# A change to a kernel

A Trainium2 kernel in raw Bass. Each change is traced through the code before it is run; then its result is given, and at the end why.

## The inputs

From the reference program:

~~~python
kernel_name = 'mk_decoder_preln_d1_seqx_r4_022de9'
~~~

The reference program's inputs, by name, type and shape:

~~~text
x: float32 [4, 512, 1024]
ctx_4096: float32 [4, 64, 1024]
mask_SxS2_bk0: bool [512, 64]
L0_attn_ln_w: float32 [1024]
L0_attn_ln_b: float32 [1024]
L0_attn_Wq: float32 [1024, 1024]
L0_attn_Wk: float32 [256, 1024]
L0_attn_Wv: float32 [256, 1024]
L0_attn_Wo: float32 [1024, 1024]
L0_xattn_w_q: float32 [1024, 1024]
L0_xattn_w_k: float32 [256, 1024]
L0_xattn_w_v: float32 [256, 1024]
L0_xattn_w_out: float32 [1024, 1024]
L0_ffn_route_w: float32 [8, 1024]
L0_ffn_A: float32 [8, 16, 1024]
L0_ffn_Bw: float32 [8, 1024, 16]
~~~

## The kernel

This version passes the check below. Parts that the changes do not touch are left out, as marked.

~~~python
from contextlib import ExitStack
import concourse.bass as bass
from concourse import mybir
F32 = mybir.dt.float32
F16 = mybir.dt.float16
BF16 = mybir.dt.bfloat16
I32 = mybir.dt.int32
U8 = mybir.dt.uint8
ACT = mybir.ActivationFunctionType
ALU = mybir.AluOpType
AX = mybir.AxisListType
P = 128
B, S, D = 4, 512, 1024
C = 64
H, G, DH = 32, 8, 32
R = H // G
E, LR = 8, 16
NT = S // P
KC = D // P
KV = G * DH
NQKV = D + 2 * KV
NR = G + H
EPS = 1e-5
QB = 127.0
MAGIC = 1.5 * 2.0**23
SHRINK = 1.0 / 64
MASKED = -3.3895313892515355e38
RSQRT_SEED = float(0x5F3759DF)
T_USES = NT + 4 * G + NT
MX_USES = NT * H + 2 * NT
S_USES = 3 * NT + NT * H
S_RING = 3
S_COUNT = [len(range(s, S_USES, S_RING)) for s in range(S_RING)]
POOL_CHUNKS = 2
class Chain:
    def __init__(self, eng, sem, base=0):
        self.eng, self.sem, self.base, self.n = eng, sem, base, 0
    def link(self, ins):
        self.n += 1
        ins.then_inc(self.sem, 1)
        self.eng.wait_ge(self.sem, self.base + self.n)
def bc(ap, axis, n):
    a = ap.unsqueeze(axis)
    shape = list(a.shape)
    shape[axis] = n
    return a.broadcast_to(shape)
def rsqrt(eng, ch, out, v, tmp, iters=3):
# ... lines 48 to 53 left out
PIECE = 8192
PIECES_K = KV * D // 16 // PIECE
PIECES_O = D * D // 16 // PIECE
def tile_stats(eng, ch, mean_var, parts, tile, held):
    eng.bn_stats(parts[:, 0:6], tile[:, 0:S])
    ch.link(eng.bn_stats(parts[:, 6:12], tile[:, S:D]))
    eng.memset(held, 0.0)
    ch.link(eng.bn_aggr(mean_var, parts))
DVE_LINKS_A = 79
LOTS = (("keys", KV, 0), ("values", KV, D + KV), ("queries", D, KV), ("output", D, None))
def round_weights(nc, wqT, wkT, wvT, woT, wk_lanes, wo_lanes, Wt, Wo, wm, cst):
    ctx = ExitStack()
    with ctx:
        def sb(name, shape, dt):
            return ctx.enter_context(nc.sbuf_tensor("w_" + name, shape, dt))
        def sem(name):
            return ctx.enter_context(nc.semaphore("w_" + name))
# ... lines 71 to 76 left out
        psW = [ctx.enter_context(nc.psum_tensor(f"psW{n}", [P, 1], F32)) for n in range(4)]
# ... lines 78 to 89 left out
        def _(sp):
            for n, src in enumerate((wkT, wvT, wqT, woT)):
                sp.dma_start(raw[n][:], src.rearrange("(k p) n -> p k n", p=P)).then_inc(raw_in[n], 16)
        @block.gpsimd
        def _(pool):
            pool.wait_ge(lanes_clear, 1)
            for i in range(PIECES_K + PIECES_O):
                src, j = (wk_lanes, i) if i < PIECES_K else (wo_lanes, i - PIECES_K)
                if i >= 2:
                    pool.wait_ge(piece_summed, i - 1)
                pool.dma_start(lanes[0:P:8, i % 2, 1:], src[:, j * PIECE:(j + 1) * PIECE]).then_inc(lanes_in[i % 2], 16)
        @block.tensor
        def _(pe):
            pe.wait_ge(fixed, 2)
            for n in range(4):
                if n == 0:
                    pe.wait_ge(piece_summed, PIECES_K)
                elif n < 3:
                    pe.wait_ge(summed, n)
                else:
                    pe.wait_ge(piece_summed, PIECES_K + PIECES_O)
                pe.matmul(psW[n][:], ones[:], wsum[:, n:n + 1], start=True, stop=True).then_inc(totalled, 1)
# ... lines 112 to 165 left out
def phase_a(nc, x, ln_w, ln_b, cos, sin, ident, x1, Wt, Wo, cst):
    ctx = ExitStack()
    with ctx:
        def sb(name, shape, dt):
            return ctx.enter_context(nc.sbuf_tensor("a_" + name, shape, dt))
        def pb(name, shape, dt=F32):
            return ctx.enter_context(nc.psum_tensor("a_" + name, shape, dt))
        def sem(name):
            return ctx.enter_context(nc.semaphore("a_" + name))
# ... lines 175 to 186 left out
        qs = sb("qs", [P, 2, NQKV], F32)
        rot = sb("rot", [P, NR * DH], F32)
        rot2 = sb("rot2", [P, NR * DH], F32)
        heads = sb("heads", [P, NT, NR, 3 * DH], F16)
        st = sb("st", [P, 2, 1 + R, S], F16)
        Vs = sb("Vs", [P, NT, G, 2 * DH + 1], F16)
        att = sb("att", [P, NT, D], F32)
        pt = sb("pt", [P, 2, NT, S], F32)
        lo = sb("lo", [P, 2, NT, S], F16)
# ... lines 196 to 207 left out
        nm = sb("nm", [P, 2, NT, R], F32)
        nml = sb("nml", [P, 2, NT, R, 2], F16)
        ms = sb("ms", [2 * R, 2, S], F16)
        rc = sb("rc", [P, 2, NT], F32)
        pt_hi = pt[:].bitcast(BF16).rearrange("p h c (q e) -> p h c q e", e=2)[:, :, :, :, 1]
        psT = [pb(f"psT{i}", [P, 2 * S], F16) for i in range(2)]
        psM = [pb(f"psM{i}", [P, S]) for i in range(2)]
        psS = [pb(f"psS{i}", [P, S]) for i in range(S_RING)]
        psO = pb("psO", [P, S])
        O = psO[:, 0:2 * NT * (DH + 1)].rearrange("p (h t c) -> p h t c", h=2, t=NT)
        ident_in = sem("ident_in")
        ident_cast = sem("ident_cast")
        consts = sem("consts")
# ... lines 221 to 228 left out
        t_full, t_free = sem("t_full"), sem("t_free")
        m_full, m_free = sem("m_full"), sem("m_free")
        s_full = [sem(f"s_full{i}") for i in range(S_RING)]
        s_free = [sem(f"s_free{i}") for i in range(S_RING)]
# ... lines 233 to 238 left out
        max_row = [sem(f"max_row{i}") for i in range(2)]
        lo_dve, lo_pool = sem("lo_dve"), sem("lo_pool")
        pv_done = sem("pv_done")
        o_free = sem("o_free")
# ... lines 243 to 246 left out
        x1_out = [sem(f"x1_out{t}") for t in range(NT)]
        dve_links = sem("dve_links")
        block = ctx.enter_context(nc.Block())
        def t_act(t):
            return t
        def t_group(g, n):
            return NT + 4 * g + n
        def t_out(t):
            return NT + 4 * G + t
        def s_proj(t, n):
            return 3 * t + n
        def s_score(h, c):
            return 3 * NT + NT * h + c
        @block.sync
        def _(sp):
            sp.dma_start(id32[:], ident).then_inc(ident_in, 16)
            sp.dma_start(cs[:], cos.rearrange("(t p) d -> p t d", p=P)).then_inc(consts, 16)
            sp.dma_start(sn[:], sin.rearrange("(t p) d -> p t d", p=P)).then_inc(consts, 16)
            sp.dma_start(lnw[:], ln_w.partition_broadcast(P)).then_inc(consts, 16)
            sp.dma_start(lnb[:], ln_b.partition_broadcast(P)).then_inc(consts, 16)
            with sp.Fori(0, B) as b:
                for t in range(NT):
                    sp.wait_ge(x1_out[t], 16 * b + 16)
                    sp.dma_start(xt[:, t, :], x[bass.ds(b, 1), t * P:(t + 1) * P, :].rearrange("o p n -> (o p) n")).then_inc(x_in[t], 16)
                for g in range(G):
                    sp.wait_ge(t_free, 2 + b * T_USES + t_group(g, 3) + 1)
                    for r in range(R):
                        sp.dma_start(st[96:98, g % 2, 1 + r, :], ms[2 * r:2 * r + 2, g % 2, :]).then_inc(max_row[g % 2], 16)
                for t in range(NT):
                    sp.wait_ge(x1_ready, b * NT + t + 1)
                    sp.dma_start(x1[bass.ds(b, 1), t * P:(t + 1) * P, :].rearrange("o p n -> (o p) n"), xt[:, t, :]).then_inc(x1_out[t], 16)
            for t in range(NT):
                sp.wait_ge(x1_out[t], 16 * B + 16)
        @block.tensor
        def _(pe):
            pe.wait_ge(ident_cast, 1)
            with pe.Fori(0, B) as b:
                def t_bank(use):
                    pe.wait_ge(t_free, b * T_USES + use + 1)
                    return psT[use % 2]
                def m_bank(use):
                    pe.wait_ge(m_free, b * MX_USES + use + 1)
                    return psM[use % 2]
                def s_bank(use):
                    s = use % S_RING
                    pe.wait_ge(s_free[s], b * S_COUNT[s] + use // S_RING + 1)
                    return psS[s]
                def transpose_act(t):
                    pe.wait_ge(q_int, b * NT + t + 1)
                    bank = t_bank(t_act(t))
                    for k in range(KC):
                        mm = pe.transpose(bank[:, k * P:(k + 1) * P], qi[:, t % 2, k * P:(k + 1) * P], id16[:])
                    mm.then_inc(t_full, 1)
                def project(t):
                    pe.wait_ge(t_free, b * T_USES + 2 + t_act(t) + 1)
                    for n in range(3):
                        bank = s_bank(s_proj(t, n))
                        for k in range(KC):
                            mm = pe.matmul(bank[:], aT[:, k, t * P:(t + 1) * P], Wt[:, k, n * S:(n + 1) * S],
                                           start=(k == 0), stop=(k == KC - 1))
                        mm.then_inc(s_full[s_proj(t, n) % S_RING], 1)
                def stack(g, n):
                    if g == 0 and n == 0:
                        pe.wait_ge(heads_hi, b * 2 * NT + 2 * NT)
                        pe.wait_ge(heads_lo, b * 3 * NT + 3 * NT)
                    bank = t_bank(t_group(g, n))
                    lot = ([g, G + R * g], [G + R * g + 1, G + R * g + 2], [G + R * g + 3])[n]
                    for i, h in enumerate(lot):
                        for t in range(NT):
                            mm = pe.transpose(bank[0:96, i * S + t * P:i * S + (t + 1) * P], heads[:, t, h, :], id16[:])
                    mm.then_inc(t_full, 1)
                def rows(g, r):
                    pe.wait_ge(t_free, b * T_USES + 2 + t_group(g, (r + 1) // 2) + 1)
                    for t in range(NT):
                        use = NT * (R * g + r) + t
                        bank = m_bank(use)
                        pe.matmul(bank[:], st[0:96, g % 2, 1 + r, t * P:(t + 1) * P], st[0:96, g % 2, 0, :],
                                  start=True, stop=True).then_inc(m_full, 1)
                def max_rows(g):
                    pe.wait_ge(max_ready, b * G + g + 1)
                    bank = t_bank(t_group(g, 3))
                    for t in range(NT):
                        mm = pe.transpose(bank[0:2 * R, t * P:(t + 1) * P],
                                          nml[:, g % 2, t, :, :].rearrange("p r a -> p (r a)"), id16[:])
                    mm.then_inc(t_full, 1)
                def scores(g, r):
                    if r == 0:
                        pe.wait_ge(max_row[g % 2], b * 16 * R * (G // 2) + 16 * R * (g // 2 + 1))
                    for c in range(NT):
                        use = s_score(R * g + r, c)
                        bank = s_bank(use)
                        pe.matmul(bank[:], st[0:98, g % 2, 0, c * P:(c + 1) * P], st[0:98, g % 2, 1 + r, :],
                                  start=True, stop=True).then_inc(s_full[use % S_RING], 1)
                def weigh(h):
                    g = h // R
                    pe.wait_ge(lo_dve, b * H + h + 1)
                    pe.wait_ge(lo_pool, b * H + h + 1)
                    if h % 2 == 0:
                        pe.wait_ge(o_free, b * (H // 2) + h // 2 + 1)
                    for t in range(NT):
                        q = slice(t * P, (t + 1) * P)
                        for c in range(NT):
                            pe.matmul(O[:, h % 2, t, :], pt_hi[:, h % 2, c, q], Vs[:, c, g, 0:DH + 1],
                                      start=(c == 0), stop=False)
                            pe.matmul(O[:, h % 2, t, 0:DH], pt_hi[:, h % 2, c, q], Vs[:, c, g, DH + 1:2 * DH + 1],
                                      start=False, stop=False)
                            mm = pe.matmul(O[:, h % 2, t, :], lo[:, h % 2, c, q], Vs[:, c, g, 0:DH + 1],
                                           start=False, stop=(c == NT - 1))
                    mm.then_inc(pv_done, 1)
                transpose_act(0)
                for t in range(NT):
                    project(t)
                    if t + 1 < NT:
                        transpose_act(t + 1)
                for n in range(3):
                    stack(0, n)
                for r in range(R):
                    rows(0, r)
                max_rows(0)
                for g in range(G):
                    ahead = g + 1 < G
                    for r in range(R):
                        scores(g, r)
                        if ahead and r == 0:
                            for n in range(3):
                                stack(g + 1, n)
                            rows(g + 1, 0)
                        if ahead and r == 1:
                            rows(g + 1, 1)
                            rows(g + 1, 2)
                        if ahead and r == 2:
                            rows(g + 1, 3)
                            max_rows(g + 1)
                        if R * g + r > 0:
                            weigh(R * g + r - 1)
                weigh(H - 1)
                for t in range(NT):
                    pe.wait_ge(o_int, b * NT + t + 1)
                    bank = t_bank(t_out(t))
                    for k in range(KC):
                        mm = pe.transpose(bank[:, k * P:(k + 1) * P], qi[:, t % 2, k * P:(k + 1) * P], id16[:])
                    mm.then_inc(t_full, 1)
                    pe.wait_ge(t_free, b * T_USES + 2 + t_out(t) + 1)
                    for n in range(2):
                        bank = m_bank(NT * H + 2 * t + n)
                        for k in range(KC):
                            mm = pe.matmul(bank[:], oT[:, t % 2, k, :], Wo[:, k, n * S:(n + 1) * S],
                                           start=(k == 0), stop=(k == KC - 1))
                        mm.then_inc(m_full, 1)
        @block.scalar
        def _(act):
            act.wait_ge(fixed, 1)
            with act.Fori(0, B) as b:
                def t_take(use):
                    act.wait_ge(t_full, b * T_USES + use + 1)
                    return psT[use % 2]
                def s_take(use):
                    s = use % S_RING
                    act.wait_ge(s_full[s], b * S_COUNT[s] + use // S_RING + 1)
                    return psS[s], s_free[s]
                def normalise(t):
# ... lines 408 to 429 left out
                def split_heads(t):
# ... lines 431 to 437 left out
                    act.activation(heads[:, t, 0:G, 0:2 * DH].rearrange("p h (a d) -> p h a d", a=2),
                                   bc(k_, 2, 2), ACT.Copy).then_inc(heads_hi, 1)
                    act.activation(heads[:, t, G:NR, :].rearrange("p h (a d) -> p h a d", a=3)[:, :, 0:3:2, :],
                                   bc(q_, 2, 2), ACT.Copy).then_inc(heads_hi, 1)
                def lay_stack(g, n):
                    bank = t_take(t_group(g, n))
                    first, num = ((0, 2), (2, 2), (4, 1))[n]
                    act.activation(st[0:96, g % 2, first:first + num, :].rearrange("p a q -> p (a q)"),
                                   bank[0:96, 0:num * S], ACT.Copy).then_inc(t_free, 1)
                def lay_max(g):
                    bank = t_take(t_group(g, 3))
                    act.activation(ms[:, g % 2, :], bank[0:2 * R, 0:S], ACT.Copy).then_inc(t_free, 1)
                def exps(g, r):
                    h = R * g + r
                    if h >= 2:
                        act.wait_ge(pv_done, b * H + h - 1)
                    for c in range(NT):
                        bank, free = s_take(s_score(h, c))
                        act.activation(pt[:, h % 2, c, :], bank[:], ACT.Exp, scale=cst[:, 0:1]).then_inc(free, 1)
                for t in range(2):
                    normalise(t)
                to_integers(0)
# ... lines 460 to 466 left out
                    if t + 1 < NT:
                        lay_act(t + 1)
                    split_heads(t)
                for n in range(3):
                    lay_stack(0, n)
                lay_max(0)
                for g in range(G):
                    ahead = g + 1 < G
                    for r in range(R):
                        exps(g, r)
                        if ahead and r == 0:
                            for n in range(3):
                                lay_stack(g + 1, n)
                        if ahead and r == 2:
                            lay_max(g + 1)
                act.wait_ge(o_scale, b + 1)
                for t in range(NT):
                    if t >= 2:
# ... lines 485 to 492 left out
        def _(pool):
            with pool.Fori(0, B) as b:
                def scale_ln(t):
                    pool.wait_ge(xhat, b * NT + t + 1)
                    if t == 0:
                        pool.wait_ge(consts, 64)
                    pool.tensor_tensor(y[:, t % 2, :], y[:, t % 2, :], lnw[:], ALU.mult).then_inc(xw, 1)
                def rotate(t):
                    for n in range(3):
                        use = s_proj(t, n)
                        pool.wait_ge(s_free[use % S_RING], b * S_COUNT[use % S_RING] + use // S_RING + 2)
                    if t >= 1:
                        pool.wait_ge(heads_hi, b * 2 * NT + 2 * t)
                        pool.wait_ge(heads_lo, b * 3 * NT + 3 * t)
                    pool.tensor_tensor(rot[:].rearrange("p (h d) -> p h d", d=DH),
                                       qs[:, t % 2, 0:NR * DH].rearrange("p (h d) -> p h d", d=DH),
                                       bc(cs[:, t, :], 1, NR), ALU.mult).then_inc(rot_cos, 1)
                scale_ln(0)
                scale_ln(1)
                for t in range(NT):
                    if t + 2 < NT:
                        scale_ln(t + 2)
                    rotate(t)
                for h in range(H):
                    for c in range(POOL_CHUNKS):
                        use = s_score(h, c)
                        pool.wait_ge(s_free[use % S_RING], b * S_COUNT[use % S_RING] + use // S_RING + 2)
                        ins = pool.tensor_tensor(lo[:, h % 2, c, :], pt[:, h % 2, c, :], pt_hi[:, h % 2, c, :], ALU.subtract)
                    ins.then_inc(lo_pool, 1)
        @block.vector
        def _(dve):
            dve.memset(magic[:], MAGIC).then_inc(fixed, 1)
            for t in range(NT):
                dve.memset(held[:, 1 + t:2 + t], 0.0).then_inc(x1_out[t], 16)
            dve.memset(Vs[:, :, :, DH:DH + 1], 1.0).then_inc(t_free, 2)
            dve.memset(st[96:98, :, 0, :], 1.0).then_inc(m_free, 2)
            dve.memset(rc[:], 0.0).then_inc(o_free, 1)
            dve.memset(am[:], 0.0).then_inc(s_free[0], 1)
            dve.memset(oam[:], 0.0).then_inc(s_free[1], 1)
            dve.memset(osx[:], 0.0).then_inc(s_free[2], 1)
            dve.wait_ge(ident_in, 16)
            dve.tensor_copy(id16[:], id32[:]).then_inc(ident_cast, 1)
            dve.wait_ge(consts, 64)
            with dve.Fori(0, B) as b:
                ch = Chain(dve, dve_links, b * DVE_LINKS_A)
                def m_take(use):
                    dve.wait_ge(m_full, b * MX_USES + use + 1)
                    return psM[use % 2]
# ... lines 541 to 547 left out
                def shift_ln(t):
                    dve.wait_ge(xw, b * NT + t + 1)
                    ch.link(dve.tensor_tensor(y[:, t % 2, :], y[:, t % 2, :], lnb[:], ALU.add))
                    ch.link(dve.tensor_reduce(am[:, t:t + 1], y[:, t % 2, :], AX.X, ALU.max, apply_absolute_value=True))
                    ch.link(dve.tensor_scalar(am[:, t:t + 1], am[:, t:t + 1], EPS, None, ALU.max))
                    ch.link(dve.tensor_scalar(sx[:, t:t + 1], am[:, t:t + 1], SHRINK / QB, None, ALU.mult))
                    ch.link(dve.reciprocal(sq[:, t:t + 1], am[:, t:t + 1]))
                    dve.tensor_scalar(sq[:, t:t + 1], sq[:, t:t + 1], QB, None, ALU.mult).then_inc(tok_scale, 1)
                def quantise(t):
                    dve.wait_ge(q_magic, b * NT + t + 1)
                    if t >= 2:
                        dve.wait_ge(t_full, b * T_USES + t_act(t - 2) + 1)
                    dve.tensor_scalar(qi[:, t % 2, :], y[:, t % 2, :], MAGIC, QB, ALU.subtract, ALU.min).then_inc(q_int, 1)
                def rotate(t):
# ... lines 562 to 572 left out
                    dve.tensor_tensor(Vs[:, t, :, DH + 1:], qs[:, t % 2, D + KV:NQKV].rearrange("p (g d) -> p g d", g=G),
                                      Vs[:, t, :, 0:DH], ALU.subtract).then_inc(heads_lo, 1)
                    dve.wait_ge(heads_hi, b * 2 * NT + 2 * t + 1)
                    r_ = rot[:].rearrange("p (h d) -> p h d", d=DH)
                    dve.tensor_tensor(heads[:, t, 0:G, 2 * DH:], r_[:, 0:G, :], heads[:, t, 0:G, 0:DH],
                                      ALU.subtract).then_inc(heads_lo, 1)
                    dve.wait_ge(heads_hi, b * 2 * NT + 2 * t + 2)
                    dve.tensor_tensor(heads[:, t, G:, DH:2 * DH], r_[:, G:, :], heads[:, t, G:, 0:DH],
                                      ALU.subtract).then_inc(heads_lo, 1)
                def maxima(g, r):
                    for t in range(NT):
                        use = NT * (R * g + r) + t
                        bank = m_take(use)
                        dve.tensor_reduce(nm[:, g % 2, t, r:r + 1], bank[:], AX.X, ALU.max, negate=True).then_inc(m_free, 1)
                def split_max(g):
                    dve.wait_ge(m_free, 2 + b * MX_USES + NT * R * (g + 1))
                    ch.link(dve.tensor_copy(nml[:, g % 2, :, :, 0], nm[:, g % 2, :, :]))
                    dve.tensor_tensor(nml[:, g % 2, :, :, 1], nm[:, g % 2, :, :], nml[:, g % 2, :, :, 0],
                                      ALU.subtract).then_inc(max_ready, 1)
                def low(h):
                    for c in range(POOL_CHUNKS, NT):
                        use = s_score(h, c)
                        dve.wait_ge(s_free[use % S_RING], b * S_COUNT[use % S_RING] + use // S_RING + 2)
                        ins = dve.tensor_tensor(lo[:, h % 2, c, :], pt[:, h % 2, c, :], pt_hi[:, h % 2, c, :], ALU.subtract)
                    ins.then_inc(lo_dve, 1)
                def divide(pair):
                    dve.wait_ge(pv_done, b * H + 2 * pair + 2)
                    ch.link(dve.reciprocal(rc[:], O[:, :, :, DH]))
                    dve.tensor_tensor(att[:, :, 2 * pair * DH:2 * (pair + 1) * DH].rearrange("p t (h d) -> p h t d", d=DH),
                                      O[:, :, :, 0:DH], bc(rc[:], 3, DH), ALU.mult).then_inc(o_free, 1)
                shift_ln(0)
                quantise(0)
                for t in range(NT):
                    if t + 1 < NT:
                        shift_ln(t + 1)
                        quantise(t + 1)
                    rotate(t)
                for r in range(R):
                    maxima(0, r)
                split_max(0)
                for g in range(G):
                    ahead = g + 1 < G
                    for r in range(R):
                        h = R * g + r
                        if ahead and r == 0:
                            maxima(g + 1, 0)
                        if ahead and r == 1:
                            maxima(g + 1, 1)
                            maxima(g + 1, 2)
                        if ahead and r == 2:
                            maxima(g + 1, 3)
                            split_max(g + 1)
                        low(h)
                        if h % 2 == 0 and h > 0:
                            divide(h // 2 - 1)
                divide(H // 2 - 1)
                dve.wait_ge(o_free, 1 + (b + 1) * (H // 2))
                ch.link(dve.tensor_reduce(oam[:], att[:], AX.X, ALU.max, apply_absolute_value=True))
                ch.link(dve.tensor_scalar(oam[:], oam[:], cst[:, 1:2], EPS, ALU.mult, ALU.max))
                ch.link(dve.reciprocal(osq[:], oam[:]))
                ch.link(dve.tensor_scalar(osx[:], oam[:], cst[:, 3:4], None, ALU.mult))
                dve.tensor_scalar(osq[:], osq[:], cst[:, 2:3], None, ALU.mult).then_inc(o_scale, 1)
                for t in range(NT):
                    dve.wait_ge(o_magic, b * NT + t + 1)
                    dve.wait_ge(t_full, b * T_USES + (t_out(t - 2) if t >= 2 else t_act(NT - 2 + t)) + 1)
                    dve.tensor_scalar(qi[:, t % 2, :], y[:, t % 2, :], MAGIC, QB, ALU.subtract, ALU.min).then_inc(o_int, 1)
                for t in range(NT):
# ... lines 640 to 647 left out
UP = 64.0
GP = G // 2
HC = KC // 2
NH = 2 * R
NE = E * LR
Q_USES = 2 + G + NT
W_USES = 4 * NT
X_USES = 2 * NT + GP * NT + 2 * NT + 2 * NT + NT
SPLITS = (("wq", KC * D), ("wout", KC * D), ("wk", KC * KV), ("wv", KC * KV), ("ra", KC * (NE + E)), ("bw", D))
DVE_LINKS_B = 102
def split_weights(nc, sources, parts):
    ctx = ExitStack()
    with ctx:
        raw = {n: ctx.enter_context(nc.sbuf_tensor("s_raw_" + n, [P, cols], F32)) for n, cols in SPLITS}
        raw_in = {n: ctx.enter_context(nc.semaphore("s_raw_in_" + n)) for n, _ in SPLITS}
        high = ctx.enter_context(nc.semaphore("s_high"))
        block = ctx.enter_context(nc.Block())
        @block.sync
        def _(sp):
            for n, cols in SPLITS:
                src = sources[n]
                k = src.shape[0] // P
                sp.dma_start(raw[n][:].rearrange("p (k n) -> p k n", k=k),
                             src.rearrange("(k p) n -> p k n", p=P)).then_inc(raw_in[n], 16)
        @block.scalar
        def _(act):
            for n, cols in SPLITS:
                act.wait_ge(raw_in[n], 16)
                act.activation(parts[n][0], raw[n][:], ACT.Copy, scale=UP).then_inc(high, 1)
        @block.vector
        def _(dve):
            for i, (n, cols) in enumerate(SPLITS):
                dve.wait_ge(high, i + 1)
                dve.scalar_tensor_tensor(parts[n][1], raw[n][:], UP, parts[n][0], ALU.mult, ALU.subtract)
def phase_b(nc, x1, ctxT, mask, ident, out, parts):
    ctx = ExitStack()
    with ctx:
        def sb(name, shape, dt):
            return ctx.enter_context(nc.sbuf_tensor("b_" + name, shape, dt))
        def pb(name, shape, dt=F32):
            return ctx.enter_context(nc.psum_tensor("b_" + name, shape, dt))
        def sem(name):
            return ctx.enter_context(nc.semaphore("b_" + name))
        def cols(name, k):
            return [p.rearrange("p (k n) -> p k n", k=k) for p in parts[name]]
# ... lines 693 to 701 left out
        att = sb("att", [P, NT, D], F32)
# ... lines 703 to 722 left out
        rc = sb("rc", [P, 4, 2], F32)
# ... lines 724 to 732 left out
        O = psV[:, 0:4 * 2 * (DH + 1)].rearrange("p (a h c) -> p a h c", a=4, h=2)
# ... lines 734 to 830 left out
                def scores(u):
                    gp, t = divmod(u, NT)
                    if t == 0:
                        pe.wait_ge(q_free, b * Q_USES + 2 + q_heads(2 * gp + 1) + 1)
                    pe.wait_ge(c_free, b * GP * NT + u + 1)
                    pe.matmul(psC[:], idb[:], bc(mb[:, t, :], 1, NH), start=True, stop=False)
                    for i in range(2):
                        g = 2 * gp + i
                        q = [p[:, g, t * P:(t + 1) * P] for p in qT]
                        mm = products(psC[:, R * i:R * i + R, :], three(q, [p[:, g] for p in kB]), first=False, last=(i == 1))
                    mm.then_inc(c_full, 1)
# ... lines 842 to 848 left out
                def weigh(u):
                    gp, t = divmod(u, NT)
                    pe.wait_ge(x_free, b * X_USES + 2 + x_p(u) + 1)
                    pe.wait_ge(v_free, b * GP * NT + u + 1)
                    for j in range(4):
                        g = 2 * gp + j // 2
                        mm = products(O[:, j, :, :], three([p[:, u % 2, j, :] for p in pT], [p[:, g] for p in vB]))
                    mm.then_inc(v_full, 1)
# ... lines 857 to 1016 left out
                def low(use, pair_key, src_cols=None, view=None):
                    hi, lo = pair_key
                    dve.wait_ge(x_hi, b * X_USES + use + 1)
                    bank = psX[use % 2]
                    src = bank[:] if src_cols is None else bank[:, 0:src_cols]
                    if view is not None:
                        src = src.rearrange("p (k q) -> p k q", k=view)
                    dve.tensor_tensor(lo, src, hi, ALU.subtract).then_inc(x_free, 1)
# ... lines 1025 to 1045 left out
                def divide(u):
                    gp, t = divmod(u, NT)
                    dve.wait_ge(v_full, b * GP * NT + u + 1)
                    ch.link(dve.reciprocal(rc[:], O[:, :, :, DH]))
                    dve.tensor_tensor(att[:, t, gp * NH * DH:(gp + 1) * NH * DH].rearrange("p (a h d) -> p a h d", a=4, h=2),
                                      O[:, :, :, 0:DH], bc(rc[:], 3, DH), ALU.mult).then_inc(v_free, 1)
# ... lines 1052 to 1128 left out
def build(nc, x, wqT, wkT, wvT, woT, wk_lanes, wo_lanes, ln_w, ln_b, cos, sin, ident, ctxT, mask, xwq, xwk, xwv, xwout, ra, bw, out):
    x1 = nc.dram_tensor("x1", (B, S, D), F32, kind="Internal").ap()
    with (
        nc.sbuf_tensor("Wt", [P, KC, NQKV], F16) as Wt,
        nc.sbuf_tensor("Wo", [P, KC, D], F16) as Wo,
        nc.sbuf_tensor("wm", [P, 4], F32) as wm,
        nc.sbuf_tensor("cst", [P, 4], F32) as cst,
# ... lines 1136 to 1139 left out
    with ctx:
        parts = {n: [ctx.enter_context(nc.sbuf_tensor(f"{n}_{p}", [P, cols], F16))[:] for p in ("hi", "lo")]
# ... lines 1142 to 1144 left out
def kernel(x, ctx_4096, mask_SxS2_bk0, L0_attn_ln_w, L0_attn_ln_b, L0_attn_Wq, L0_attn_Wk, L0_attn_Wv, L0_attn_Wo,
# ... lines 1146 to 1177 left out
    aps = {n: nc.dram_tensor(n, a.shape, mybir.dt.from_np(a.dtype), kind="ExternalInput").ap() for n, a in arrays.items()}
    out = nc.dram_tensor("out", (B, S, D), mybir.dt.float32, kind="ExternalOutput").ap()
# ... lines 1180 to 1183 left out
~~~

## The check

Each version is built for the chip and then run in the instruction-level simulator with its race detector on. The run must end, and the outputs must be finite and agree with the reference within bounds. A version can fail by a data race, a semaphore race, a deadlock, NaN or inf, wrong values, a read of memory that it has not written, or a refusal by the build. The simulator fills memory that was never written with NaN and refuses most reads of bytes that still belong to an earlier tile. The race detector takes semaphore waits and drains, with what follows from them, as order. Queue order serves between TensorE's matmuls and transposes, except in the row-tile case below; on another engine it does not order a compute instruction's write after an earlier compute instruction's read, whatever the distance. It also counts as data races, when nothing orders them, two engines on one PSUM bank and 32-partition quadrant, reads included; two matmuls from different row tiles of one tiling mode into one bank and quadrant; and two Pool instructions in which different Q7 cores both read or both write the same 16 partitions, the cores being counted from each operand's start partition. A wait on an engine's compute instruction covers its earlier compute instructions. Most reads of SBUF or PSUM bytes last written under another tensor's name are refused, padding included.

## Change 1, to the kernel above

~~~diff
--- before.py
+++ after.py
@@ -59,7 +59,13 @@
     ch.link(eng.bn_stats(parts[:, 6:12], tile[:, S:D]))
     eng.memset(held, 0.0)
     ch.link(eng.bn_aggr(mean_var, parts))
-DVE_LINKS_A = 79
+STEPS = NT * H
+PER_G = NT * R
+EARLY = PER_G + 6
+STACK_AT = {2: 0, 4: 1, 6: 2}
+MAX_AT = 11
+SPLIT_AT = MAX_AT - 1
+DVE_LINKS_A = 95
 LOTS = (("keys", KV, 0), ("values", KV, D + KV), ("queries", D, KV), ("output", D, None))
 def round_weights(nc, wqT, wkT, wvT, woT, wk_lanes, wo_lanes, Wt, Wo, wm, cst):
     ctx = ExitStack()
@@ -188,7 +194,7 @@
         rot = sb("rot", [P, NR * DH], F32)
         rot2 = sb("rot2", [P, NR * DH], F32)
         heads = sb("heads", [P, NT, NR, 3 * DH], F16)
-        st = sb("st", [P, 2, 1 + R, S], F16)
+        st = sb("st", [P, 3, 1 + R, S], F16)
         Vs = sb("Vs", [P, NT, G, 2 * DH + 1], F16)
         att = sb("att", [P, NT, D], F32)
         pt = sb("pt", [P, 2, NT, S], F32)
@@ -208,13 +214,15 @@
         nm = sb("nm", [P, 2, NT, R], F32)
         nml = sb("nml", [P, 2, NT, R, 2], F16)
         ms = sb("ms", [2 * R, 2, S], F16)
-        rc = sb("rc", [P, 2, NT], F32)
-        pt_hi = pt[:].bitcast(BF16).rearrange("p h c (q e) -> p h c q e", e=2)[:, :, :, :, 1]
+        rc = sb("rc", [P, 3, NT], F32)
+        pts = [pt[:, 0], pt[:, 1], y[:].rearrange("p a (c q) -> p (a c) q", q=S)]
+        los = [lo[:, 0], lo[:, 1], qs[:, 0, 0:NT * S // 2].bitcast(F16).rearrange("p (c q) -> p c q", q=S)]
+        pt_hi = [a.bitcast(BF16).rearrange("p c (q e) -> p c q e", e=2)[:, :, :, 1] for a in pts]
         psT = [pb(f"psT{i}", [P, 2 * S], F16) for i in range(2)]
         psM = [pb(f"psM{i}", [P, S]) for i in range(2)]
         psS = [pb(f"psS{i}", [P, S]) for i in range(S_RING)]
         psO = pb("psO", [P, S])
-        O = psO[:, 0:2 * NT * (DH + 1)].rearrange("p (h t c) -> p h t c", h=2, t=NT)
+        O = psO[:, 0:3 * NT * (DH + 1)].rearrange("p (h t c) -> p h t c", h=3, t=NT)
         ident_in = sem("ident_in")
         ident_cast = sem("ident_cast")
         consts = sem("consts")
@@ -247,16 +255,25 @@
         x1_out = [sem(f"x1_out{t}") for t in range(NT)]
         dve_links = sem("dve_links")
         block = ctx.enter_context(nc.Block())
+        t_order = [("act", t) for t in range(NT)]
+        t_order += [("stack", g, n) for g in range(2) for n in range(3)] + [("max", 0)]
+        for g in range(G):
+            t_order += [("stack", g + 2, n) for n in range(3) if g + 2 < G] + [("max", g + 1)] * (g + 1 < G)
+        t_order += [("out", t) for t in range(NT)]
+        assert len(t_order) == T_USES
+        t_place = {use: i for i, use in enumerate(t_order)}
         def t_act(t):
-            return t
-        def t_group(g, n):
-            return NT + 4 * g + n
+            return t_place["act", t]
+        def t_stack(g, n):
+            return t_place["stack", g, n]
+        def t_max(g):
+            return t_place["max", g]
         def t_out(t):
-            return NT + 4 * G + t
+            return t_place["out", t]
         def s_proj(t, n):
             return 3 * t + n
-        def s_score(h, c):
-            return 3 * NT + NT * h + c
+        def s_score(step):
+            return 3 * NT + step
         @block.sync
         def _(sp):
             sp.dma_start(id32[:], ident).then_inc(ident_in, 16)
@@ -269,9 +286,9 @@
                     sp.wait_ge(x1_out[t], 16 * b + 16)
                     sp.dma_start(xt[:, t, :], x[bass.ds(b, 1), t * P:(t + 1) * P, :].rearrange("o p n -> (o p) n")).then_inc(x_in[t], 16)
                 for g in range(G):
-                    sp.wait_ge(t_free, 2 + b * T_USES + t_group(g, 3) + 1)
+                    sp.wait_ge(t_free, 2 + b * T_USES + t_max(g) + 1)
                     for r in range(R):
-                        sp.dma_start(st[96:98, g % 2, 1 + r, :], ms[2 * r:2 * r + 2, g % 2, :]).then_inc(max_row[g % 2], 16)
+                        sp.dma_start(st[96:98, g % 3, 1 + r, :], ms[2 * r:2 * r + 2, g % 2, :]).then_inc(max_row[g % 2], 16)
                 for t in range(NT):
                     sp.wait_ge(x1_ready, b * NT + t + 1)
                     sp.dma_start(x1[bass.ds(b, 1), t * P:(t + 1) * P, :].rearrange("o p n -> (o p) n"), xt[:, t, :]).then_inc(x1_out[t], 16)
@@ -309,50 +326,49 @@
                     if g == 0 and n == 0:
                         pe.wait_ge(heads_hi, b * 2 * NT + 2 * NT)
                         pe.wait_ge(heads_lo, b * 3 * NT + 3 * NT)
-                    bank = t_bank(t_group(g, n))
+                    bank = t_bank(t_stack(g, n))
                     lot = ([g, G + R * g], [G + R * g + 1, G + R * g + 2], [G + R * g + 3])[n]
                     for i, h in enumerate(lot):
                         for t in range(NT):
                             mm = pe.transpose(bank[0:96, i * S + t * P:i * S + (t + 1) * P], heads[:, t, h, :], id16[:])
                     mm.then_inc(t_full, 1)
-                def rows(g, r):
-                    pe.wait_ge(t_free, b * T_USES + 2 + t_group(g, (r + 1) // 2) + 1)
-                    for t in range(NT):
-                        use = NT * (R * g + r) + t
-                        bank = m_bank(use)
-                        pe.matmul(bank[:], st[0:96, g % 2, 1 + r, t * P:(t + 1) * P], st[0:96, g % 2, 0, :],
-                                  start=True, stop=True).then_inc(m_full, 1)
+                def rows(w):
+                    g, r, t = w // PER_G, w // NT % R, w % NT
+                    pe.wait_ge(t_free, b * T_USES + 2 + t_stack(g, (r + 1) // 2) + 1)
+                    bank = m_bank(w)
+                    pe.matmul(bank[:], st[0:96, g % 3, 1 + r, t * P:(t + 1) * P], st[0:96, g % 3, 0, :],
+                              start=True, stop=True).then_inc(m_full, 1)
                 def max_rows(g):
                     pe.wait_ge(max_ready, b * G + g + 1)
-                    bank = t_bank(t_group(g, 3))
+                    bank = t_bank(t_max(g))
                     for t in range(NT):
                         mm = pe.transpose(bank[0:2 * R, t * P:(t + 1) * P],
                                           nml[:, g % 2, t, :, :].rearrange("p r a -> p (r a)"), id16[:])
                     mm.then_inc(t_full, 1)
-                def scores(g, r):
-                    if r == 0:
+                def scores(step):
+                    g, r, c = step // PER_G, step // NT % R, step % NT
+                    if step % PER_G == 0:
                         pe.wait_ge(max_row[g % 2], b * 16 * R * (G // 2) + 16 * R * (g // 2 + 1))
+                    use = s_score(step)
+                    bank = s_bank(use)
+                    pe.matmul(bank[:], st[0:98, g % 3, 0, c * P:(c + 1) * P], st[0:98, g % 3, 1 + r, :],
+                              start=True, stop=True).then_inc(s_full[use % S_RING], 1)
+                def weigh(h, t):
+                    g = h // R
+                    if t == 0:
+                        pe.wait_ge(lo_dve, b * H + h + 1)
+                        pe.wait_ge(lo_pool, b * H + h + 1)
+                        pe.wait_ge(o_free, b * H + h + 1)
+                    q = slice(t * P, (t + 1) * P)
                     for c in range(NT):
-                        use = s_score(R * g + r, c)
-                        bank = s_bank(use)
-                        pe.matmul(bank[:], st[0:98, g % 2, 0, c * P:(c + 1) * P], st[0:98, g % 2, 1 + r, :],
-                                  start=True, stop=True).then_inc(s_full[use % S_RING], 1)
-                def weigh(h):
-                    g = h // R
-                    pe.wait_ge(lo_dve, b * H + h + 1)
-                    pe.wait_ge(lo_pool, b * H + h + 1)
-                    if h % 2 == 0:
-                        pe.wait_ge(o_free, b * (H // 2) + h // 2 + 1)
-                    for t in range(NT):
-                        q = slice(t * P, (t + 1) * P)
-                        for c in range(NT):
-                            pe.matmul(O[:, h % 2, t, :], pt_hi[:, h % 2, c, q], Vs[:, c, g, 0:DH + 1],
-                                      start=(c == 0), stop=False)
-                            pe.matmul(O[:, h % 2, t, 0:DH], pt_hi[:, h % 2, c, q], Vs[:, c, g, DH + 1:2 * DH + 1],
-                                      start=False, stop=False)
-                            mm = pe.matmul(O[:, h % 2, t, :], lo[:, h % 2, c, q], Vs[:, c, g, 0:DH + 1],
-                                           start=False, stop=(c == NT - 1))
-                    mm.then_inc(pv_done, 1)
+                        pe.matmul(O[:, h % 3, t, :], pt_hi[h % 3][:, c, q], Vs[:, c, g, 0:DH + 1],
+                                  start=(c == 0), stop=False)
+                        pe.matmul(O[:, h % 3, t, 0:DH], pt_hi[h % 3][:, c, q], Vs[:, c, g, DH + 1:2 * DH + 1],
+                                  start=False, stop=False)
+                        mm = pe.matmul(O[:, h % 3, t, :], los[h % 3][:, c, q], Vs[:, c, g, 0:DH + 1],
+                                       start=False, stop=(c == NT - 1))
+                    if t == NT - 1:
+                        mm.then_inc(pv_done, 1)
                 transpose_act(0)
                 for t in range(NT):
                     project(t)
@@ -360,26 +376,28 @@
                         transpose_act(t + 1)
                 for n in range(3):
                     stack(0, n)
-                for r in range(R):
-                    rows(0, r)
+                for w in range(PER_G):
+                    rows(w)
+                for n in range(3):
+                    stack(1, n)
                 max_rows(0)
-                for g in range(G):
-                    ahead = g + 1 < G
-                    for r in range(R):
-                        scores(g, r)
-                        if ahead and r == 0:
-                            for n in range(3):
-                                stack(g + 1, n)
-                            rows(g + 1, 0)
-                        if ahead and r == 1:
-                            rows(g + 1, 1)
-                            rows(g + 1, 2)
-                        if ahead and r == 2:
-                            rows(g + 1, 3)
-                            max_rows(g + 1)
-                        if R * g + r > 0:
-                            weigh(R * g + r - 1)
-                weigh(H - 1)
+                for w in range(PER_G, EARLY):
+                    rows(w)
+                for step in range(STEPS):
+                    g, i = divmod(step, PER_G)
+                    h, c = divmod(step, NT)
+                    scores(step)
+                    if step + EARLY < STEPS:
+                        rows(step + EARLY)
+                    if i in STACK_AT and g + 2 < G:
+                        stack(g + 2, STACK_AT[i])
+                    if i == MAX_AT and g + 1 < G:
+                        max_rows(g + 1)
+                    if h >= 2:
+                        weigh(h - 2, c)
+                for h in range(H - 2, H):
+                    for t in range(NT):
+                        weigh(h, t)
                 for t in range(NT):
                     pe.wait_ge(o_int, b * NT + t + 1)
                     bank = t_bank(t_out(t))
@@ -440,20 +458,19 @@
                     act.activation(heads[:, t, G:NR, :].rearrange("p h (a d) -> p h a d", a=3)[:, :, 0:3:2, :],
                                    bc(q_, 2, 2), ACT.Copy).then_inc(heads_hi, 1)
                 def lay_stack(g, n):
-                    bank = t_take(t_group(g, n))
+                    bank = t_take(t_stack(g, n))
                     first, num = ((0, 2), (2, 2), (4, 1))[n]
-                    act.activation(st[0:96, g % 2, first:first + num, :].rearrange("p a q -> p (a q)"),
+                    act.activation(st[0:96, g % 3, first:first + num, :].rearrange("p a q -> p (a q)"),
                                    bank[0:96, 0:num * S], ACT.Copy).then_inc(t_free, 1)
                 def lay_max(g):
-                    bank = t_take(t_group(g, 3))
+                    bank = t_take(t_max(g))
                     act.activation(ms[:, g % 2, :], bank[0:2 * R, 0:S], ACT.Copy).then_inc(t_free, 1)
-                def exps(g, r):
-                    h = R * g + r
-                    if h >= 2:
-                        act.wait_ge(pv_done, b * H + h - 1)
-                    for c in range(NT):
-                        bank, free = s_take(s_score(h, c))
-                        act.activation(pt[:, h % 2, c, :], bank[:], ACT.Exp, scale=cst[:, 0:1]).then_inc(free, 1)
+                def exps(step):
+                    h, c = divmod(step, NT)
+                    if h >= 3 and c == 0:
+                        act.wait_ge(pv_done, b * H + h - 2)
+                    bank, free = s_take(s_score(step))
+                    act.activation(pts[h % 3][:, c, :], bank[:], ACT.Exp, scale=cst[:, 0:1]).then_inc(free, 1)
                 for t in range(2):
                     normalise(t)
                 to_integers(0)
@@ -467,18 +484,17 @@
                     if t + 1 < NT:
                         lay_act(t + 1)
                     split_heads(t)
-                for n in range(3):
-                    lay_stack(0, n)
+                for g in range(2):
+                    for n in range(3):
+                        lay_stack(g, n)
                 lay_max(0)
-                for g in range(G):
-                    ahead = g + 1 < G
-                    for r in range(R):
-                        exps(g, r)
-                        if ahead and r == 0:
-                            for n in range(3):
-                                lay_stack(g + 1, n)
-                        if ahead and r == 2:
-                            lay_max(g + 1)
+                for step in range(STEPS):
+                    g, i = divmod(step, PER_G)
+                    exps(step)
+                    if i in STACK_AT and g + 2 < G:
+                        lay_stack(g + 2, STACK_AT[i])
+                    if i == MAX_AT and g + 1 < G:
+                        lay_max(g + 1)
                 act.wait_ge(o_scale, b + 1)
                 for t in range(NT):
                     if t >= 2:
@@ -515,9 +531,9 @@
                     rotate(t)
                 for h in range(H):
                     for c in range(POOL_CHUNKS):
-                        use = s_score(h, c)
+                        use = s_score(NT * h + c)
                         pool.wait_ge(s_free[use % S_RING], b * S_COUNT[use % S_RING] + use // S_RING + 2)
-                        ins = pool.tensor_tensor(lo[:, h % 2, c, :], pt[:, h % 2, c, :], pt_hi[:, h % 2, c, :], ALU.subtract)
+                        ins = pool.tensor_tensor(los[h % 3][:, c, :], pts[h % 3][:, c, :], pt_hi[h % 3][:, c, :], ALU.subtract)
                     ins.then_inc(lo_pool, 1)
         @block.vector
         def _(dve):
@@ -526,7 +542,7 @@
                 dve.memset(held[:, 1 + t:2 + t], 0.0).then_inc(x1_out[t], 16)
             dve.memset(Vs[:, :, :, DH:DH + 1], 1.0).then_inc(t_free, 2)
             dve.memset(st[96:98, :, 0, :], 1.0).then_inc(m_free, 2)
-            dve.memset(rc[:], 0.0).then_inc(o_free, 1)
+            dve.memset(rc[:], 0.0).then_inc(o_free, 3)
             dve.memset(am[:], 0.0).then_inc(s_free[0], 1)
             dve.memset(oam[:], 0.0).then_inc(s_free[1], 1)
             dve.memset(osx[:], 0.0).then_inc(s_free[2], 1)
@@ -579,27 +595,26 @@
                     dve.wait_ge(heads_hi, b * 2 * NT + 2 * t + 2)
                     dve.tensor_tensor(heads[:, t, G:, DH:2 * DH], r_[:, G:, :], heads[:, t, G:, 0:DH],
                                       ALU.subtract).then_inc(heads_lo, 1)
-                def maxima(g, r):
-                    for t in range(NT):
-                        use = NT * (R * g + r) + t
-                        bank = m_take(use)
-                        dve.tensor_reduce(nm[:, g % 2, t, r:r + 1], bank[:], AX.X, ALU.max, negate=True).then_inc(m_free, 1)
+                def maxima(w):
+                    g, r, t = w // PER_G, w // NT % R, w % NT
+                    bank = m_take(w)
+                    dve.tensor_reduce(nm[:, g % 2, t, r:r + 1], bank[:], AX.X, ALU.max, negate=True).then_inc(m_free, 1)
                 def split_max(g):
                     dve.wait_ge(m_free, 2 + b * MX_USES + NT * R * (g + 1))
                     ch.link(dve.tensor_copy(nml[:, g % 2, :, :, 0], nm[:, g % 2, :, :]))
                     dve.tensor_tensor(nml[:, g % 2, :, :, 1], nm[:, g % 2, :, :], nml[:, g % 2, :, :, 0],
                                       ALU.subtract).then_inc(max_ready, 1)
-                def low(h):
-                    for c in range(POOL_CHUNKS, NT):
-                        use = s_score(h, c)
-                        dve.wait_ge(s_free[use % S_RING], b * S_COUNT[use % S_RING] + use // S_RING + 2)
-                        ins = dve.tensor_tensor(lo[:, h % 2, c, :], pt[:, h % 2, c, :], pt_hi[:, h % 2, c, :], ALU.subtract)
-                    ins.then_inc(lo_dve, 1)
-                def divide(pair):
-                    dve.wait_ge(pv_done, b * H + 2 * pair + 2)
-                    ch.link(dve.reciprocal(rc[:], O[:, :, :, DH]))
-                    dve.tensor_tensor(att[:, :, 2 * pair * DH:2 * (pair + 1) * DH].rearrange("p t (h d) -> p h t d", d=DH),
-                                      O[:, :, :, 0:DH], bc(rc[:], 3, DH), ALU.mult).then_inc(o_free, 1)
+                def low(h, c):
+                    use = s_score(NT * h + c)
+                    dve.wait_ge(s_free[use % S_RING], b * S_COUNT[use % S_RING] + use // S_RING + 2)
+                    ins = dve.tensor_tensor(los[h % 3][:, c, :], pts[h % 3][:, c, :], pt_hi[h % 3][:, c, :], ALU.subtract)
+                    if c == NT - 1:
+                        ins.then_inc(lo_dve, 1)
+                def divide(h):
+                    dve.wait_ge(pv_done, b * H + h + 1)
+                    ch.link(dve.reciprocal(rc[:, h % 3, :], O[:, h % 3, :, DH]))
+                    dve.tensor_tensor(att[:, :, h * DH:(h + 1) * DH], O[:, h % 3, :, 0:DH], bc(rc[:, h % 3, :], 2, DH),
+                                      ALU.mult).then_inc(o_free, 1)
                 shift_ln(0)
                 quantise(0)
                 for t in range(NT):
@@ -607,26 +622,27 @@
                         shift_ln(t + 1)
                         quantise(t + 1)
                     rotate(t)
-                for r in range(R):
-                    maxima(0, r)
+                for w in range(PER_G):
+                    maxima(w)
                 split_max(0)
-                for g in range(G):
-                    ahead = g + 1 < G
-                    for r in range(R):
-                        h = R * g + r
-                        if ahead and r == 0:
-                            maxima(g + 1, 0)
-                        if ahead and r == 1:
-                            maxima(g + 1, 1)
-                            maxima(g + 1, 2)
-                        if ahead and r == 2:
-                            maxima(g + 1, 3)
-                            split_max(g + 1)
-                        low(h)
-                        if h % 2 == 0 and h > 0:
-                            divide(h // 2 - 1)
-                divide(H // 2 - 1)
-                dve.wait_ge(o_free, 1 + (b + 1) * (H // 2))
+                for w in range(PER_G, EARLY):
+                    maxima(w)
+                for step in range(STEPS):
+                    g, i = divmod(step, PER_G)
+                    h, c = divmod(step, NT)
+                    if step + EARLY < STEPS:
+                        maxima(step + EARLY)
+                    if i == SPLIT_AT and g + 1 < G:
+                        split_max(g + 1)
+                    if h >= 1 and c < NT - POOL_CHUNKS:
+                        low(h - 1, POOL_CHUNKS + c)
+                    if h >= 3 and c == 2:
+                        divide(h - 3)
+                for c in range(POOL_CHUNKS, NT):
+                    low(H - 1, c)
+                for h in range(H - 3, H):
+                    divide(h)
+                dve.wait_ge(o_free, 3 + (b + 1) * H)
                 ch.link(dve.tensor_reduce(oam[:], att[:], AX.X, ALU.max, apply_absolute_value=True))
                 ch.link(dve.tensor_scalar(oam[:], oam[:], cst[:, 1:2], EPS, ALU.mult, ALU.max))
                 ch.link(dve.reciprocal(osq[:], oam[:]))
~~~

### Trace

1. Hunks, in order.
 - Constants: `EARLY = 22`, `STACK_AT`, `MAX_AT = 11`, `SPLIT_AT = 10`, and `DVE_LINKS_A` 79 to 95.
 - `st` goes from 2 to 3 slots.
 - `rc` becomes `[P, 3, NT]`. `pts`/`los` gain a third slot over `y` and `qs[:, 0]`. `O` becomes three head slots in `psO`.
 - `t_order`/`t_place` replace the `psT` use numbers, and `s_score` takes a step.
 - SP: the DMA targets slot `g % 3`.
 - PE: `rows`, `scores` and `weigh` become per step. `weigh` waits on `o_free` per head.
 - ACT: `exps` per step, with `pv_done` at distance 3.
 - Pool: `los`/`pts` slots by `h % 3`.
 - DVE: `o_free` starts at 3, `maxima`/`low` per step, `divide` per head, and a new end wait.

2. Constants and shapes. `divide` has one link; 16 calls become 32, and 79 + 16 = 95. `O` takes 3·4·33 = 396 fp32 of 512, so it stays in one 2 KiB bank. `los[2]` takes 1024 fp32 columns of `qs`, which is 2048 F16 = 4·512. `y` is indexed `y[:, t % 2, :]` with rows of D, and regroups as 2·2 chunks of 512. `st` grows by 5·512·2 = 5120 bytes per partition; the total cannot be formed because several declarations are left out. The memset `st[96:98, :, 0, :]` covers the new slot, and the DMAs fill rows 1 to 4 there before `scores` reads them.

3. Does the `psT` order agree on both sides? `t_order` has 4 + 7 + 18 + 7 + 4 = 40 entries, and `T_USES` is 4 + 32 + 4 = 40. PE issues act, stack(0), stack(1), max(0), then per group stacks at i = 2, 4, 6 and max at 11. ACT lays them in the same order. With `t_free` starting at 2, use u waits for u + 1, meaning u - 1 releases, so use u - 2 has been emptied. Consistent.

4. Is `st` overwritten too soon? `lay_stack(g + 2, n)` writes slot (g + 2) % 3, last used by group g - 1. PE issues that stack after all `scores` of g - 1, and matmuls complete in program order, so the `t_full` increment covers those reads. The DMA into `st[96:98, g % 3]` follows `max_rows(g)`, issued at group g - 1, i = 11, later than `scores` of g - 3. `ms[:, g % 2]` is rewritten for g after `scores(g - 2)` waited for its 64 counts on `max_row`. Closed.

5. Do the maxima keep up? At DVE i = 10, `maxima(step + EARLY)` has reached w = 16g + 32, and `split_max(g + 1)` needs w through 16g + 31. Use 16g + 32 writes `nm` slot g % 2, not the slot being split. `split_max(g + 1)` waits for its own engine's count 2 + 16(g + 2), already due. `nml` slot (g + 1) % 2 was last read by `max_rows(g - 1)`; PE work later than it has raised `m_full` counts that DVE has waited for.

6. Deadlock? Take PE step 4h. `scores` needs the exps three uses earlier. `exps(4h)` waits `pv_done` for `weigh(h - 3)`, which PE finishes at step 4(h - 1) + 3. `weigh(h - 2, 0)` needs `low(h - 2)`, done by DVE at step 4(h - 1) + 1, whose `maxima` needs only PE's rows of that same step. `max_rows(g + 1)` at i = 11 needs DVE's i = 10, which needs rows through PE's i = 10. `divide(h - 3)` at c = 2 needs a `weigh` that PE finished in the previous head. In the tail, `weigh(30)` and `weigh(31)` need `o_free` 31 and 32, i.e. 28 and 29 divides; the loop ran `divide` for heads 0 to 28, which is 29. No cycle among the printed waits.

7. Are the borrowed `y` and `qs` free? The first `exps` into `y` is head 2, behind scores. Those stand behind `stack(0, 0)`, which waits for `heads_lo` and `heads_hi`, and behind the transposes that waited for `q_int`; the last `quantise` and `rotate` reads precede them. Pool's `los[2]` writes follow `s_free` from those exps. In later rounds `exps` waits for `pv_done` of head h - 3 before rewriting `pts`, and Pool and DVE wait for that exp before rewriting `los`. The final `y` use comes behind `o_scale`, which follows the last divide. `normalise` is left out, so its own waits are not judged.

8. `rc` slots: `ch.link` waits after the reciprocal, and the next divide's link covers the earlier multiply, three heads before that slot is rewritten. `att` receives D columns head by head; the end wait 3 + 32(b + 1) matches 32 increments per round.

9. What separates PE's writes from DVE's reads in `psO`? Formerly `weigh` of an even head waited for `o_free` at h // 2 + 1 with one initial credit, so head 2 waited for `divide(0)`; PE and DVE took turns at the bank. Now `dve.memset(rc[:], 0.0).then_inc(o_free, 3)` gives three credits and `pe.wait_ge(o_free, b * H + h + 1)` asks for h + 1. `weigh(1)` asks for 2 and `weigh(2)` for 3; both pass before any divide.

10. Run it: PE issues `weigh(0, 0..3)` at steps 8 to 11 and raises `pv_done` to 1. It issues `weigh(1, 0..3)` at steps 12 to 15. DVE reaches `divide(0)` at step 14, where `dve.wait_ge(pv_done, b * H + h + 1)` asks only for 1. Its reciprocal reads `O[:, 0, :, DH]` while the matmuls of `weigh(1)` write `O[:, 1, ...]`. Does another wait order them? DVE's preceding `maxima(36)` follows PE's `rows(36)` at step 14, thus after `weigh(1, 1)`, but `weigh(1, 2)` and `weigh(1, 3)` come behind it. PE needs no divide before those.

11. The columns are disjoint, but the slots share one bank on all 128 partitions. The Trainium skill's PSUM page says that TensorE writing and VectorE reading one bank and quadrant at once raises a collision, disjoint columns included. So the slot protocol protects bytes, not the bank. A middle head repeats it: `divide(9)` at DVE step 50 stands against `weigh(10)` at PE steps 48 to 51. In the tail, `divide(29)` needs `pv_done` at head 29 while `weigh(30)` and `weigh(31)` proceed on their credits.

12. Do the matmuls within PE clash in `psO`? `start=(c == 0)` clears the bank's bits, but each (h, t) group is finished before the next begins, so finished sums stay.

13. Forecast: the ring, link count and slot reuse hold up, and no hang appears. The unordered DVE reads and PE writes of the single bank `psO` exist on every schedule, first at `divide(0)` against `weigh(1, 2)` onward. A data race is expected as the first failure.

Verdict before the run: it fails with a data race (chance of passing: 4 in 100).

### Result

The version failed with a data race.

~~~text
PsumBankConflict: PSUM bank conflict (core 0): DVE READ(a_psO) and the earlier PE WRITE(a_psO) both use PSUM bank 7, partitions 0-31, and nothing orders them: the earlier instruction is PE instruction #350 and engine DVE is only synchronized with PE instructions through #324.
Prior Instruction I-1143 :  PE Matmult out=[dt.float32@a_psO_set+231:[[512, 128], [1, 33]]] in=[dt.float16@a_Vs_set+1560:[[2080, 128], [1, 33]], dt.float16@a_lo_set+3968:[[4096, 128], [1, 128]]] start_tensor_calc=False stop_tensor_calc=True tile_size=(128, 128) tile_position=(0, 0)  update:S[a_pv_done]++1
Current Instruction I-5600 : DVE Reciprocal wait:S[a_pv_done]>=R[DVE_tmp_5597] out=[dt.float32@a_rc_set:[[12, 128], [1, 4]]] in=[dt.float32@a_psO_set+32:[[512, 128], [33, 4]]]  update:S[a_dve_links]++1
~~~

## Trying a fix

Steps 9 to 11 found this: the Reciprocal waiting on pv_done reads a_psO in bank 7 while PE #350 writes column 231, head slot 1. One initial o_free credit makes the engines alternate; divide must move to c == 0, because PE step 4h then needs divide(h - 3).

~~~diff
--- before.py
+++ after.py
@@ -543,5 +543,5 @@
             dve.memset(Vs[:, :, :, DH:DH + 1], 1.0).then_inc(t_free, 2)
             dve.memset(st[96:98, :, 0, :], 1.0).then_inc(m_free, 2)
-            dve.memset(rc[:], 0.0).then_inc(o_free, 3)
+            dve.memset(rc[:], 0.0).then_inc(o_free, 1)
             dve.memset(am[:], 0.0).then_inc(s_free[0], 1)
             dve.memset(oam[:], 0.0).then_inc(s_free[1], 1)
@@ -637,5 +637,5 @@
                     if h >= 1 and c < NT - POOL_CHUNKS:
                         low(h - 1, POOL_CHUNKS + c)
-                    if h >= 3 and c == 2:
+                    if h >= 3 and c == 0:
                         divide(h - 3)
                 for c in range(POOL_CHUNKS, NT):
@@ -643,5 +643,5 @@
                 for h in range(H - 3, H):
                     divide(h)
-                dve.wait_ge(o_free, 3 + (b + 1) * H)
+                dve.wait_ge(o_free, 1 + (b + 1) * H)
                 ch.link(dve.tensor_reduce(oam[:], att[:], AX.X, ALU.max, apply_absolute_value=True))
                 ch.link(dve.tensor_scalar(oam[:], oam[:], cst[:, 1:2], EPS, ALU.mult, ALU.max))
~~~

weigh(h) now waits for divide(h - 1), and divide(h) waits for weigh(h), so psO has one user at a time. The risk is deadlock: divide(h - 3) at DVE step 4h needs rows issued before the blocked weigh(h - 2, 0), an exp of step 4h - 2 and a weigh ended at 4h - 1, so no cycle appears. The tail alternates too. A race in left-out lines over borrowed y or qs remains possible. Chance of passing: 83 in 100.

The patched version passed the check.

The run confirms that one credit with the moved `divide` removes the race without a hang; it was not run on a chip. The patch cures the fault, giving up any overlap of `weigh(h)` with `divide(h - 1)`, which leaves the three `O` slots without that use. "divide must move to c == 0" is too strong: `divide(h - 2)` at the end of c == 3 would also come before PE's wait. The new place was not tested alone.

## Why change 1 failed

The rule that decides the case comes from the check and the Trainium skill's PSUM page: two engines may not touch one bank and quadrant together, disjoint columns included. Before the change, one credit per pair and a `divide` that waited for both heads of the pair made PE and DVE alternate at `psO`.

On a chip the fault can show whenever the accesses overlap in time: the page reports `PSUM_COLLISION` and mostly wrong data in colliding reads.

The trace in hindsight. The forecast was right, by the real cause. Steps 9 to 11 decided it: step 10 placed DVE's last order at `rows(36)` and left `weigh(1, 2)` and `weigh(1, 3)` open.

Recounted: 95 links, 40 `psT` uses, 396 columns, 29 divides before the tail, and step 50 for `divide(9)` all hold.

Step 7 left `normalise` unjudged, and step 2 could form no space total. The patched version keeps the borrowed `y` and `qs` slots, the third `st` slot and the two-bank `psT` ring of step 3, so its pass settles those points for the simulator. It does not confirm step 6 as it stood, with three credits and `divide` at c == 2: those were patched, and the failing run stopped at the race.

To carry over. When a handover between two engines through PSUM is made finer, as here from pairs to single heads, count its credits per PSUM bank and quadrant rather than per column slot, and check that one engine's access to a slot is ordered against the other engine's accesses to its neighbours in that bank and quadrant.
